# A change to a kernel

A Trainium2 kernel in raw Bass. Each change is traced through the code before it is run; then its result is given, and at the end why.

## The inputs

The reference program's inputs, by name, type and shape:

~~~text
x: float32 [32, 128, 128]
cond_1024: float32 [32, 128]
L0_cond_W_z: float32 [128, 128]
L0_cond_U_z: float32 [128, 128]
L0_cond_C_z: float32 [128, 128]
L0_cond_b_z: float32 [128]
L0_cond_W_r: float32 [128, 128]
L0_cond_U_r: float32 [128, 128]
L0_cond_C_r: float32 [128, 128]
L0_cond_b_r: float32 [128]
L0_cond_W: float32 [128, 128]
L0_cond_U: float32 [128, 128]
L0_cond_C: float32 [128, 128]
L0_cond_b: float32 [128]
L0_attn_W_in: float32 [128, 648]
L0_attn_conv_w: float32 [384, 16]
L0_attn_conv_b: float32 [384]
L0_attn_dt_bias: float32 [8]
L0_attn_A_log: float32 [8]
L0_attn_D: float32 [8]
L0_attn_init_states: float32 [8, 32, 64]
L0_attn_norm_w: float32 [256]
L0_attn_W_out: float32 [256, 128]
L0_attn_W_nl: float32 [128, 128]
L0_attn_b_nl: float32 [128]
L0_cond2_WQ_w: float32 [128, 1024]
L0_cond2_WQ_b: float32 [1024]
L0_cond2_WK_w: float32 [128, 1024]
L0_cond2_WK_b: float32 [1024]
L0_cond2_WV_w: float32 [128, 1024]
L0_cond2_WV_b: float32 [1024]
L0_cond2_WO_w: float32 [1024, 128]
L0_cond2_WO_b: float32 [128]
L0_ffn_router_kernel_DE: float32 [128, 8]
L0_ffn_kernel_gating_EDF: float32 [8, 128, 256]
L0_ffn_kernel_up_EDF: float32 [8, 128, 256]
L0_ffn_kernel_down_EFD: float32 [8, 256, 128]
L1_cond_Wx: float32 [128, 512]
L1_cond_Wh: float32 [128, 512]
L1_cond_b: float32 [512]
L1_attn_wq: float32 [128, 128]
L1_attn_bq: float32 [128]
L1_attn_wk: float32 [128, 128]
L1_attn_bk: float32 [128]
L1_attn_wv: float32 [128, 128]
L1_attn_bv: float32 [128]
L1_attn_wo: float32 [128, 128]
L1_attn_bo: float32 [128]
L1_attn_rel_bias: float32 [32, 16]
L1_cond2_Wx: float32 [128, 512]
L1_cond2_Wh: float32 [128, 512]
L1_cond2_b: float32 [512]
L1_ffn_sw1: float32 [128, 256]
L1_ffn_sw2: float32 [128, 256]
L1_ffn_sw3: float32 [256, 128]
L1_ffn_ew1: float32 [8, 128, 256]
L1_ffn_ew2: float32 [8, 128, 256]
L1_ffn_ew3: float32 [8, 256, 128]
L1_ffn_rw: float32 [128, 8]
L1_ffn_rb: float32 [8]
~~~

## The kernel

This version passes the check below. Parts that the changes do not touch are left out, as marked.

~~~python
import concourse.bass as bass
from concourse import mybir
from contextlib import ExitStack
from itertools import chain
import struct
F32 = mybir.dt.float32
F32R = mybir.dt.float32r
BF16 = mybir.dt.bfloat16
ALU = mybir.AluOpType
ACT = mybir.ActivationFunctionType
AX = mybir.AxisListType
NB, T, D = 32, 128, 128
class Signals:
# ... lines 14 to 21 left out
    def inc(self, name, *key, by=1):
        self.value[name] = self.value.get(name, 0) + by
        if self.counting:
            self.place[(name, *key)] = self.value[name]
        return self.sem(name), by
    def dma(self, name, *key):
        return self.inc(name, *key, by=16)
    def at(self, name, *key):
        if self.counting:
            return self.sem(name), 1
        return self.sem(name), self.place[(name, *key)]
# ... lines 33 to 50 left out
def bc(ap, axis, n):
    a = ap.unsqueeze(axis)
    shape = list(a.shape)
    shape[axis] = n
    return a.broadcast_to(shape)
def mm(e, out, lhsT, rhs, start, stop):
    return e.matmul(out, lhsT, rhs, start=start, stop=stop, skip_group_check=True)
# ... lines 58 to 63 left out
        last = mm(e, out[j:j + 32, o:o + 32], w[:, j:j + 32], h, False, True)
    return last
def act(e, out, in_, func, bias=0.0, scale=1.0):
    return e.activation(out, in_, func, bias=bias, scale=scale)
def stt(e, out, a, s, b, op0, op1):
    return e.scalar_tensor_tensor(out=out, in0=a, scalar=s, in1=b, op0=op0, op1=op1)
def ts(e, out, a, s1, op0, s2=None, op1=None):
    if op1 is None:
        return e.tensor_scalar(out, a, s1, None, op0)
    return e.tensor_scalar(out, a, s1, s2, op0, op1)
def red(e, out, a, op):
    return e.tensor_reduce(out, a, axis=AX.X, op=op)
# ... lines 76 to 78 left out
    return v.rearrange("(p o) -> p o", o=1)
def flat(t, un):
    return t[:, un[0]:un[0] + len(un), :].rearrange("p b t -> p (b t)")
UNITS = [list(range(i, i + 4)) for i in range(0, NB, 4)]
PAIRS = [list(range(i, i + 2)) for i in range(0, NB, 2)]
GATES = ("L0_cond_W_z", "L0_cond_W_r", "L0_cond_W", "L0_cond_U_z", "L0_cond_U_r", "L0_cond_U",
# ... lines 85 to 91 stand in the diff
A_LEAD, A_PROJ, A_VAL, A_TURN, A_OUT = 15, 31, 2, 5, 12
MIX_K, MIX_T = (0, 28), (24, 0)
ROUTE_TURN = 9
APREP_BEAT = 132
def program(nc, I, out):
    with ExitStack() as ctx:
# ... lines 98 to 107 left out
class Kernel:
    def __init__(self, nc, ctx, I, out):
        self.nc, self.ctx, self.I, self.out = nc, ctx, I, out
        self.sig = Signals(nc, ctx)
        self.at, self.inc, self.dma = self.sig.at, self.sig.inc, self.sig.dma
        sb = self.sb
# ... lines 114 to 120 stand in the diff
        self.hr = [[sb(f"hr{i}{j}", [128, 512], F32R) for j in range(2)] for i in range(4)]
        with nc.sbuf_tensor("work", [128, 74 * 256], F32) as self.work:
            pass
        self.wres = sb("wres", [128, 14, 768], F32R)
        sb("worktail", [128, 74 * 256 - 14 * 768])
        self.catt = sb("catt", [128, 36 * 256])
# ... lines 127 to 133 left out
    def sb(self, name, shape, dt=F32):
        return self.ctx.enter_context(self.nc.sbuf_tensor(name, shape, dt))
    def area(self, base, shape, dt=F32):
        n = 1
        for s in shape[1:]:
            n *= s
        words = n if dt == F32 else (n + 1) // 2
        t, at = base
        assert at + words <= t.shape[1], (at, words, t.shape)
        base[1] = at + words
        v = t[0:shape[0], at:at + words]
        if dt != F32:
            v = v.bitcast(dt)
        if len(shape) == 3:
            v = v.rearrange("p (a b) -> p a b", b=shape[2])
        elif len(shape) == 4:
            v = v.rearrange("p (a b c) -> p a b c", b=shape[2], c=shape[3])
        return v
# ... lines 152 to 179 left out
    def gpsimd(self, e):
        self.constants_pool(e)
        weave(self.gru_pool(e))
        weave(self.conv_pool(e), self.mamba_pool(e, 0), self.mamba_pool(e, 1))
        weave(self.cond2_pool(e, 0), self.cond2_pool(e, 1))
        self.mix_pool(e, 0)
        self.attn_pool(e)
# ... lines 187 to 192 stand in the diff
        self.attn_sp(e)
        self.mix_sp(e, 1)
    def lay_constants(self):
        sb = self.sb
        self.ident = sb("ident", [128, 128])
        self.identb = sb("identb", [128, 128], BF16)
# ... lines 199 to 209 left out
        self.xt = self.area([self.work, 0], [128, NB, D])
    def constants_pool(self, e):
        at, inc, then = self.at, self.inc, self.then
        then(e, e.memset(self.ident[:], 0.0), "const", "zero")
        then(e, sel(e, self.ident[:], self.ident[:], ALU.not_equal, 1.0, 0, [[-1, 128]], 1), "const", "ident")
        e.tensor_copy(self.identb[:], self.ident[:]).then_inc(*inc("const", "identb"))
# ... lines 216 to 219 left out
        ts(e, self.triq[:], self.tri[:], 0.25, ALU.mult).then_inc(*inc("const", "triq"))
    def late_constants_pool(self, e):
        inc, then = self.inc, self.then
# ... lines 223 to 240 left out
    def load_sp(self, e):
        I, dma = self.I, self.dma
        e.dma_start(self.cond[:], I["cond_1024"]).then_inc(*dma("ld.cond"))
        for i, n in enumerate(GATES):
            e.dma_start(self.gw[:, i, :], I[n]).then_inc(*dma("ld.gates"))
        for i, n in enumerate(("L0_cond_b_z", "L0_cond_b_r", "L0_cond_b")):
            e.dma_start(self.gb[:, i:i + 1], col(I[n])).then_inc(*dma("ld.gates"))
# ... lines 248 to 251 left out
    def load_x(self, e, u):
        src = self.I["x"][u * 8:u * 8 + 8].rearrange("b t d -> t b d")
        e.dma_start(self.xt[:, u * 8:u * 8 + 8, :], src).then_inc(*self.dma(f"ld.x{u}"))
    def load_pe(self, e):
        at, inc = self.at, self.inc
        e.wait_ge(*at("ld.cond"))
        e.wait_ge(*at("const", "ident"))
        e.transpose(self.bank[0][:, 0:32], self.cond[:], self.ident[0:32, 0:32]).then_inc(*inc("condt"))
        for u in range(8):
# ... lines 261 to 265 left out
            for j in range(4):
                last = e.transpose(B[:, j * 128:(j + 1) * 128], self.xt[:, 4 * u + j, :], self.ident[:])
            last.then_inc(*inc("xt", u))
    def load_act(self, e):
        at, inc = self.at, self.inc
# ... lines 271 to 273 left out
        act(e, self.condT[:], self.bank[0][:, 0:32], ACT.Copy).then_inc(*inc("condT", 1))
        act(e, self.condT2[:], self.bank[0][:, 0:32], ACT.Copy, scale=2.0).then_inc(*inc("condT", 2))
        for u in range(0, 8, 2):
            e.wait_ge(*at("xt", u))
            act(e, flat(self.X, UNITS[u]), self.bank[2 + u % 4][:], ACT.Copy).then_inc(*inc("xin.act", u))
    def load_dve(self, e):
        at, inc = self.at, self.inc
        for u in range(1, 8, 2):
            e.wait_ge(*at("xt", u))
            e.tensor_copy(flat(self.X, UNITS[u]), self.bank[2 + u % 4][:]).then_inc(*inc("xin.dve", u))
    def lay_gru(self):
        sb = self.sb
# ... lines 286 to 301 left out
    def gru_condition_pe(self, e, g, odd):
        BR, BZ = self.gru_banks(8 * g + odd)
        mm(e, BR[:, 0:256].rearrange("p (g s b) -> p g s b", g=2, s=4), self.ident[:],
           bc(self.gV[:, 1:3, :], 2, 4), True, False)
        mm(e, self.gru_parts(g, odd)[2], self.ident[:], bc(self.gV[:, 0, :], 1, 4), True, False)
    def gru_inputs_pe(self, e, g, odd):
        at = self.at
        xq = self.X[:, :, 8 * g + odd:8 * g + 8:2]
# ... lines 310 to 318 left out
        at, inc, gw = self.at, self.inc, self.gw
# ... lines 320 to 328 left out
        for _ in self.gru_inputs_pe(e, 0, 0):
# ... lines 330 to 355 left out
    def gru_warm_pe(self, e, t, n):
        B = self.gru_banks(t // 8 * 8 + 9 - t % 8 // 4)[1]
        for _ in range(n):
            mm(e, B[:, 128:512].rearrange("p (a c) -> p a c", a=3), self.identb[:], bc(self.identb[:], 1, 3), t < 4, True)
    def gru_condition_act(self, e, g, odd, bank):
        BR, BZ = self.gru_banks(8 * g + odd)
        if bank == "R":
            act(e, BR[:, 0:256].rearrange("p (g s b) -> p g s b", g=2, s=4), bc(self.gV[:, 1:3, :], 2, 4), ACT.Copy).then_inc(
                *self.inc("gru.c", g, odd, bank))
        else:
            act(e, self.gru_parts(g, odd)[2], bc(self.gV[:, 0, :], 1, 4), ACT.Copy).then_inc(*self.inc("gru.c", g, odd, bank))
    def gru_act(self, e):
        at, inc, th = self.at, self.inc, self.gth
# ... lines 369 to 384 left out
    def gru_dve(self, e):
        at, inc, gw, gb, th = self.at, self.inc, self.gw, self.gb, self.gth
        e.wait_ge(*at("ld.gates"))
        for i in (0, 1):
            ts(e, self.gn[:, i, :], gw[:, 3 + i, :], -0.125, ALU.mult)
        for i in (0, 1, 6, 7):
            ts(e, gw[:, i, :], gw[:, i, :], 0.5, ALU.mult)
        for i in (3, 4, 5):
            ts(e, gw[:, i, :], gw[:, i, :], 0.25, ALU.mult)
        ts(e, gb[:, 0:2], gb[:, 0:2], 0.5, ALU.mult).then_inc(*inc("gru.w", "w"))
        e.memset(self.gzh[:], 0.0).then_inc(*inc("gru.k", -1))
        e.memset(self.gh[1][:], 0.0).then_inc(*inc("gru.h", -1))
        for t in range(T):
# ... lines 398 to 400 left out
            stt(e, self.grh[:], th[:, 1, :], 1.0, hp, ALU.add, ALU.mult).then_inc(*inc("gru.rh", t))
            e.wait_ge(*at("gru.tz", t))
            stt(e, self.gq[:], th[:, 0, :], -1.0, hp, ALU.add, ALU.mult).then_inc(*inc("gru.q", t))
            e.wait_ge(*at("gru.hh", t))
            stt(e, self.gzh[:], th[:, 0, :], 1.0, self.ghh[:], ALU.add, ALU.mult).then_inc(*inc("gru.k", t))
# ... lines 406 to 408 left out
            stt(e, hn, self.gq[:], -0.5, self.gzh[:], ALU.mult, ALU.add).then_inc(*inc("gru.h", t))
            yield
    def gru_pool(self, e):
        at, inc = self.at, self.inc
        rest = self.late_constants_pool(e)
        for t in range(T):
            e.wait_ge(*at("gru.h", t))
# ... lines 416 to 421 stand in the diff
        self.win = sb("win", [128, 648])
        self.wout = sb("wout", [128, 2, 128])
        self.wnl = sb("wnl", [128, 128])
        self.bnl = sb("bnl", [128, 1])
        self.nw = sb("nw", [128, 2])
        self.cw = sb("cw", [128, 3, 16])
        self.cb = sb("cb", [128, 3])
        self.dtb = sb("dtb", [128, 8])
        self.alog = sb("alog", [128, 8])
        self.dcol = sb("dcol", [128, 2])
# ... lines 432 to 438 stand in the diff
        self.c0b = [ar(128, 512) for _ in range(3)]
        self.XP = [ar(128, 4, 144) for _ in range(3)]
        self.cth = [ar(128, 512) for _ in range(2)]
        c = [self.catt, 6144]
        self.adt, self.dth, self.ec, self.q1, self.q2, self.q3 = (self.area(c, [128, NB, 8]) for _ in range(6))
        self.mw = []
        for wk in range(2):
            wc = [self.catt, wk * 3072]
            m = {"E": [self.area(wc, [128, 8, 128]) for _ in range(2)], "z": [self.area(wc, [128, 256]) for _ in range(2)]}
            m |= {"xdt": ar(128, 256), "cbm": ar(128, 128), "y4": ar(128, 4, 256), "sq": self.area(c, [128, 256]),
                  "ss": ar(128, 4), "yT": ar(128, 2, 512), "tm": ar(128, 512)}
            self.mw.append(m)
    def mprep_load(self, e):
        I = self.I
        pairs = [(self.win[:], I["L0_attn_W_in"]),
# ... lines 454 to 456 left out
                 (self.cw[:], I["L0_attn_conv_w"].rearrange("(c p) k -> p c k", p=128)),
                 (self.dtb[:], bc(I["L0_attn_dt_bias"], 0, 128)),
                 (self.alog[:], bc(I["L0_attn_A_log"], 0, 128)),
                 (self.h0[:], I["L0_attn_init_states"].rearrange("(c h) q n -> (h q) c n", c=2))]
        for c in range(2):
            pairs.append((self.nw[:, c:c + 1], col(I["L0_attn_norm_w"][c * 128:c * 128 + 128])))
            for j in range(4):
                pairs.append((self.dcol[32 * j:32 * j + 32, c:c + 1],
# ... lines 465 to 470 stand in the diff
        for _ in range(T - 6):
            yield
        e.wait_ge(*self.at("ld.mamba"))
        for c in range(2):
            last = e.transpose(self.bank[1][0:64, c * 128:c * 128 + 128], self.h0[:, c, :], self.ident[:])
        last.then_inc(*self.inc("mprep.h0"))
    def mprep_act(self, e):
        for _ in range(14):
            yield
        e.wait_ge(*self.at("ld.mamba"))
        act(e, self.alog[:], self.alog[:], ACT.Exp).then_inc(*self.inc("mprep.act", "A"))
        for _ in range(T - 20):
            yield
        e.wait_ge(*self.at("mprep.h0"))
        act(e, self.h0T[:], self.bank[1][0:64, 0:256], ACT.Copy, scale=0.5).then_inc(*self.inc("mprep.act", "h0"))
    def mprep_dve(self, e):
        at, inc = self.at, self.inc
        for _ in range(8):
            yield
        e.wait_ge(*at("ld.mamba"))
        for c in range(2):
            ts(e, self.wout[:, c, :], self.wout[:, c, :], self.nw[:, c:c + 1], ALU.mult)
            yield
        self.then(e, ts(e, self.dcol[:], self.dcol[:], 0.5, ALU.mult), "mprep.dve", "D")
        e.wait_ge(*at("const", "ident"))
# ... lines 496 to 507 stand in the diff
        at, B = self.at, self.bank[0]
        e.wait_ge(*at("gru.g", T - 1))
        e.wait_ge(*at("mprep.dve", "A"))
        e.wait_ge(*at("mprep.act", "h0"))
        P = B[:, 0:256].rearrange("p (b h) -> p b h", h=8)
        for b in range(NB):
            last = mm(e, P[:, b, :], self.G[:, b, :], self.win[:, 640:648], True, True)
        last.then_inc(*self.inc("mdt.pe", "x"))
        for _ in range(12):
# ... lines 517 to 522 left out
        at = self.at
        e.wait_ge(*at("mdt.dve", "e"))
        act(e, self.q1, self.q1, ACT.Exp).then_inc(*self.inc("mdt.act", "e"))
        for _ in range(12):
# ... lines 527 to 530 left out
    def mdt_dve(self, e):
        at, then = self.at, self.then
# ... lines 533 to 535 left out
        then(e, e.tensor_tensor(x, P, bc(self.dtb[:], 1, NB), ALU.add), "mdt.dve", "x")
# ... lines 537 to 539 left out
        then(e, ts(e, z, ex, 2.0, ALU.add), "mdt.dve", "z2")
# ... lines 541 to 544 left out
        then(e, ts(e, q, ex, 1 / 19, ALU.mult, 1 / 17, ALU.add), "mdt.dve", "q")
        for k in (15, 13, 11, 9, 7, 5, 3, 1):
            then(e, e.tensor_tensor(q, q, ex, ALU.mult), "mdt.dve", "qm", k)
            then(e, ts(e, q, q, 1.0 / k, ALU.add), "mdt.dve", "qa", k)
            yield
        e.tensor_tensor(q, q, z, ALU.mult)
        then(e, ts(e, x, x, 0.0, ALU.max, 0.5, ALU.mult), "mdt.dve", "xp")
        then(e, e.tensor_tensor(x, x, q, ALU.add), "mdt.dve", "dt")
        yield
        then(e, e.tensor_tensor(a, x, bc(self.alog[:], 1, NB), ALU.mult), "mdt.dve", "ah")
        ts(e, a, a, 2.0, ALU.mult).then_inc(*self.inc("mdt.dve", "a"))
        yield
    def conv_pe(self, e):
        at, inc = self.at, self.inc
# ... lines 559 to 585 stand in the diff
        def taps_out(n):
            u, c = n // 3, n % 3
            e.wait_ge(*at("conv.taps", n))
            if u >= 4 and c == 0:
                e.wait_ge(*at(f"mw{u % 2}.pe", "y", (u - 4) // 2 * 4 + 3))
            act(e, self.cvb[u % 4][:, c, :], BT[:], ACT.Identity, bias=self.cb[:, c:c + 1]).then_inc(*inc("conv.b", n))
        def tanh(n):
            e.wait_ge(*at("conv.acc", n))
            if n >= 2:
# ... lines 595 to 600 stand in the diff
                if n:
                    taps_out(n - 1)
# ... lines 603 to 613 stand in the diff
            yield
        taps_out(n - 1)
        tanh(n - 2)
        for _ in range(4):
            yield
        tanh(n - 1)
    def conv_dve(self, e):
        at, inc = self.at, self.inc
        def silu(n):
            u, c, th = n // 3, n % 3, self.cth[n % 2]
            cv, C0 = self.cvb[u % 4], self.c0b[u % 3]
            e.wait_ge(*at("conv.th", n))
            if c < 2:
                stt(e, cv[:, c, :], th, 1.0, cv[:, c, :], ALU.add, ALU.mult).then_inc(*inc("conv.silu", n))
            else:
                if u >= 3:
# ... lines 630 to 636 stand in the diff
            for c in range(3):
                X, acc = self.XP[n % 3], self.cvb[u % 4][:, c, :].rearrange("p (b t) -> p b t", b=4)
                yield
                if n:
                    silu(n - 1)
                e.wait_ge(*at("conv.b", n))
                for k in range(NT, 16):
                    if k > NT:
# ... lines 645 to 656 stand in the diff
            e.memset(x[:, :, 0:16], 0.0).then_inc(*self.inc("conv.pad"))
        return
        yield
    def mamba_turns(self, wk, i):
        for _ in range(MAMBA_UNIT_TURNS[wk][i]):
            yield
    def mamba_pe(self, e, wk):
        at, inc = self.at, self.inc
        m, pe, dve, a = self.mw[wk], f"mw{wk}.pe", f"mw{wk}.dve", f"mw{wk}.act"
        B0, B1, B2 = self.bank[3 * wk:3 * wk + 3]
        def sums(n):
# ... lines 668 to 671 left out
            if n > 4 and n % 4 == 1:
                e.wait_ge(*at(dve, "X", n // 4 - 1))
# ... lines 674 to 677 left out
        def gate(n):
            e.wait_ge(*at(a, "ex", n, 0))
            mm(e, B1[:, 0:256], self.G[:, UNITS[wk + 2 * (n // 4)][n % 4], :], self.win[:, 0:256], True, True).then_inc(
                *inc(pe, "z", n))
        def cross(n):
# ... lines 683 to 688 left out
            for c in range(2):
                last = e.transpose(B2[:, c * 128:c * 128 + 128], cv[:, c, t_], self.ident[:])
            last.then_inc(*inc(pe, "bc", n))
        for _ in range(MAMBA_DT_TURNS):
# ... lines 693 to 701 left out
        for i in range(4):
# ... lines 703 to 706 left out
            e.wait_ge(*at("conv.silu", 3 * u + 2))
# ... lines 708 to 737 left out
            for h in range(2):
# ... lines 739 to 745 left out
                for j in (2 * h, 2 * h + 1):
                    for c in range(2):
                        last = e.transpose(B2[:, j % 2 * 256 + c * 128:j % 2 * 256 + c * 128 + 128],
                                           m["y4"][:, j, c * 128:c * 128 + 128], self.ident[:])
# ... lines 750 to 763 left out
    def mamba_act(self, e, wk):
        at, inc = self.at, self.inc
        m, pe, dve, me = self.mw[wk], f"mw{wk}.pe", f"mw{wk}.dve", f"mw{wk}.act"
        B0, B1, B2 = self.bank[3 * wk:3 * wk + 3]
        def decay(n):
            if n >= 2:
                e.wait_ge(*at(pe, "y", n - 2))
            b = UNITS[wk + 2 * (n // 4)][n % 4]
            for h in range(8):
                last = act(e, m["E"][n % 2][:, h, :], self.tri[:], ACT.Copy, scale=self.adt[:, b, h:h + 1])
# ... lines 774 to 792 left out
        for _ in range(MAMBA_DT_TURNS):
# ... lines 794 to 804 left out
        for i in range(4):
# ... lines 806 to 827 left out
            for h in range(2):
# ... lines 829 to 831 left out
                act(e, m["yT"][:, :, h * 256:h * 256 + 256].rearrange("p c (j t) -> p j c t", j=2),
                    B2[:].rearrange("p (j c t) -> p j c t", j=2, c=2), ACT.Copy).then_inc(*inc(me, "yT", i, h))
# ... lines 834 to 841 left out
            act(e, m["tm"][:], m["tm"][:], ACT.Sqrt).then_inc(*inc(me, "ts", i))
            for _ in range(3):
                yield
    def mamba_dve(self, e, wk):
        at, inc, then = self.at, self.inc, self.then
        m, pe, me, a = self.mw[wk], f"mw{wk}.pe", f"mw{wk}.dve", f"mw{wk}.act"
        B0, B1, B2 = self.bank[3 * wk:3 * wk + 3]
        def gate(n):
            z = m["z"][n % 2]
            e.wait_ge(*at(a, "z", n))
            stt(e, z, z, 1.0, B1[:, 0:256], ALU.add, ALU.mult).then_inc(*inc(me, "zz", n))
        for _ in range(MAMBA_DT_TURNS + 4):
# ... lines 854 to 857 left out
        for i in range(4):
            u = wk + 2 * i
            ub = UNITS[u]
# ... lines 861 to 863 left out
            for j in range(4):
# ... lines 865 to 868 left out
                e.wait_ge(*at(pe, "bc", n))
# ... lines 870 to 872 left out
                e.tensor_tensor(m["xdt"][:].rearrange("p (h q) -> p h q", h=8),
                                B2[:, 0:256].rearrange("p (h q) -> p h q", h=8), bc(self.dth[:, b, :], 2, 32),
# ... lines 875 to 877 left out
                e.tensor_tensor(E, E, bc(m["cbm"][:], 1, 8), ALU.mult).then_inc(*inc(me, "e", n))
# ... lines 879 to 885 left out
                then(e, e.tensor_tensor(y.rearrange("p (h q) -> p h q", h=8),
                                        B0[:, 256:512].rearrange("p (h q) -> p h q", h=8), bc(self.ec[:, b, :], 2, 32),
                                        ALU.mult), me, "yh", n)
                then(e, e.tensor_tensor(y, y, B0[:, 0:256], ALU.add), me, "y", n)
# ... lines 890 to 894 left out
            then(e, ts(e, m["ss"][:], m["ss"][:], 1 / 256, ALU.mult, 4e-5, ALU.add), me, "sm", i)
# ... lines 896 to 898 left out
            for j in range(4):
                ts(e, m["y4"][:, j, :], m["y4"][:, j, :], m["ss"][:, j:j + 1], ALU.mult).then_inc(*inc(me, "n", i, j))
# ... lines 901 to 904 left out
            then(e, ts(e, m["tm"][:], m["tm"][:], 1.0, ALU.add), me, "t1", i)
# ... lines 906 to 908 left out
            e.wait_ge(*at(a, "ts", i))
# ... lines 910 to 912 left out
            stt(e, flat(self.X, ub), B1[:], self.bnl[:], flat(self.X, ub), ALU.add, ALU.add).then_inc(*inc(me, "X", i))
            yield
    def mamba_pool(self, e, wk):
        for i in range(4):
            ub = UNITS[wk + 2 * i]
            e.wait_ge(*self.at(f"mw{wk}.dve", "X", i))
            e.tensor_tensor(flat(self.X, ub), flat(self.X, ub), flat(self.G, ub), ALU.add).then_inc(
                *self.inc(f"mw{wk}.pool", "X", i))
# ... lines 921 to 923 left out
    def lay_cond2(self):
        sb = self.sb
# ... lines 926 to 929 left out
        ar = lambda *s, dt=F32: self.area(ca, list(s), dt)
# ... lines 931 to 935 left out
        w = [self.work, 7680]
        self.WV = self.area(w, [128, 8, 128])
        self.akb = self.area(w, [128, 8, 2, 32])
        self.avb = self.area(w, [128, 8, 2, 32])
        self.wqT = self.area(w, [128, 8, 128])
        self.bqb = self.area(w, [128, 8, 128])
        self.avt = self.area(w, [64, 8, 128])
        self.wqk = [[self.hr[2 * i + h] for h in range(2)] for i in range(2)]
        w = [self.work, 0]
        ar = lambda *s, dt=F32: self.area(w, list(s), dt)
        self.cd = []
        for wk in range(2):
            self.cd.append({"KP": ar(128, 8, 4, 130), "pr": [ar(128, 512) for _ in range(5)] + [self.spare[:, 512 * wk:512 * wk + 512]], "sc": ar(128, 64, 4),
# ... lines 949 to 951 left out
    def cond2_biases_load(self, e):
        I = self.I
        e.dma_start(self.bo[:], col(I["L0_cond2_WO_b"])).then_inc(*self.dma("ld.cb"))
        for c in range(8):
            for d, n in ((self.ckc[:, 0, :], "L0_cond2_WQ_b"), (self.ckc[:, 1, :], "L0_cond2_WK_b"),
                         (self.bv, "L0_cond2_WV_b")):
                e.dma_start(d[:, c:c + 1], col(I[n][c * 128:c * 128 + 128])).then_inc(*self.dma("ld.cb"))
    def mamba_end(self, e):
        for wk in range(2):
            e.wait_ge(*self.at(f"mw{wk}.pool", "X", 3))
    def mamba_first_end(self, e):
        e.wait_ge(*self.at("mw0.pool", "X", 3))
        e.wait_ge(*self.at("conv.silu", 23))
    def cprep_load(self, e, queue):
        W = lambda n: self.I[n].rearrange("k (c m) -> k c m", c=8)
        self.mamba_first_end(e)
        if queue == "scalar":
            e.dma_start(self.WK, W("L0_cond2_WK_w")).then_inc(*self.dma("ld.cw1"))
            e.dma_start(self.WQ, W("L0_cond2_WQ_w")).then_inc(*self.dma("ld.cw3"))
        else:
            e.dma_start(self.WV, W("L0_cond2_WV_w")).then_inc(*self.dma("ld.cw2"))
            e.dma_start(self.WO, self.I["L0_cond2_WO_w"].rearrange("(c p) n -> p c n", p=128)).then_inc(
                *self.dma("ld.cw4"))
    def cprep_sp(self, e):
# ... lines 976 to 978 left out
        for c in range(8):
            for i in range(2):
                e.dma_start(self.avo[2 * c + i:2 * c + i + 1, :, :], self.avt[32 * i:32 * i + 32, c, :]).then_inc(
                    *self.dma("cprep.avo"))
# ... lines 983 to 986 left out
    def cprep_pe(self, e):
        at, inc, bank = self.at, self.inc, self.bank
# ... lines 989 to 997 left out
        for g in range(2):
            for i in range(4):
                last = e.transpose(bank[6 + g][:, i * 128:i * 128 + 128], self.WQ[:, 4 * g + i, :], self.ident[:])
# ... lines 1001 to 1025 left out
    def cprep_act(self, e):
        at, inc = self.at, self.inc
# ... lines 1028 to 1030 left out
        for g in range(2):
            e.wait_ge(*at("cprep.pe", "wq", g))
            act(e, self.wqT[:, 4 * g:4 * g + 4, :].rearrange("p c m -> p (c m)"), self.bank[6 + g][:], ACT.Copy).then_inc(
                *inc("cprep.act", "wq", g))
        yield
        def split(i):
            for h in range(2):
                act(e, self.wqk[i][h][0][:], (self.WQ, self.WK)[i][:, 4 * h:4 * h + 4, :].rearrange("p c m -> p (c m)"),
                    ACT.Copy).then_inc(*inc("cprep.act", "w", i, h))
        split(0)
        yield
        for g in range(2):
            e.wait_ge(*at("cprep.pe", "av", g))
            act(e, self.avt[:, 4 * g:4 * g + 4, :].rearrange("p c m -> p (c m)"), self.bank[1 + g][0:64, :],
                ACT.Copy).then_inc(*inc("cprep.act", "av", g))
# ... lines 1046 to 1048 left out
    def cprep_end_act(self, e):
        self.mamba_end(e)
        for B, x, name in ((self.bank[0], self.Gak, "Gak"), (self.bank[1], self.cak, "cak")):
            e.wait_ge(*self.at("cprep.pe", name))
            act(e, x.rearrange("p b (c i) -> p c i b", c=8), B[:].rearrange("p (c i b) -> p c i b", c=8, i=2),
                ACT.Copy).then_inc(*self.inc("cprep.act", name))
    def cprep_dve(self, e):
        at, inc = self.at, self.inc
# ... lines 1057 to 1061 left out
        for i in range(2):
            r = slice(64 * i, 64 * i + 64)
            for d, o, b in ((self.akb, 0, self.ckc[:, 1, :]), (self.avb, 256, self.bv[:])):
                last = e.tensor_tensor(d[r, :, i, :], self.bank[0][r, o:o + 256].rearrange("p (c b) -> p c b", c=8),
                                       bc(b[r], 2, 32), ALU.add)
        last.then_inc(*inc("cprep.dve", "akv"))
        e.tensor_copy(self.bqb, bc(self.ckc[:, 0, :], 2, 128)).then_inc(*inc("cprep.dve", "bqb"))
# ... lines 1069 to 1095 left out
    def cond2_pe(self, e, wk):
        at, inc = self.at, self.inc
# ... lines 1098 to 1100 left out
        for _ in range(COND2_LAG * wk):
# ... lines 1102 to 1106 left out
        for i in range(4):
# ... lines 1108 to 1122 left out
            if i:
                e.wait_ge(*at(a, "G", i - 1))
# ... lines 1125 to 1195 left out
    def cond2_act(self, e, wk):
        at, inc = self.at, self.inc
# ... lines 1198 to 1200 left out
        for _ in range(COND2_LAG * wk):
            yield
        e.wait_ge(*at(f"cd{wk}.pool"))
        def split(i):
            if i:
                e.wait_ge(*at(pe, "q", i - 1, 7))
            act(e, self.gr[wk][0][:], flat(self.X, UNITS[wk + 2 * i]), ACT.Copy).then_inc(*inc(a, "x", i))
        split(0)
        for i in range(4):
# ... lines 1210 to 1222 left out
            act(e, m["pr"][0][0:112], Bs[0:112, :], ACT.Copy).then_inc(*inc(a, "sT", i))
# ... lines 1224 to 1227 left out
            act(e, m["sc"].rearrange("p (b h) j -> p b j h", b=4), S4, ACT.Copy).then_inc(*inc(a, "s", i))
# ... lines 1229 to 1234 left out
            act(e, self.a0[wk], Bs[0:16, :], ACT.Copy).then_inc(*inc(a, "a0", i))
            for j in range(3):
# ... lines 1237 to 1242 left out
                act(e, m["AT"][0:48, j, :], Bt[0:48, 0:512], ACT.Copy).then_inc(*inc(a, "AT", i, j))
# ... lines 1244 to 1249 left out
            act(e, flat(self.G, un), Bs[:], ACT.Identity, bias=self.bo[:]).then_inc(*inc(a, "G", i))
            yield
    def cond2_dve(self, e, wk):
        at, inc, then = self.at, self.inc, self.then
# ... lines 1254 to 1260 left out
        for _ in range(COND2_LAG * wk):
# ... lines 1262 to 1267 left out
        for i in range(4):
# ... lines 1269 to 1296 left out
            e.tensor_tensor(sc, sc, bc(m["m"], 2, 4), ALU.subtract).then_inc(*inc(dve, "sm", i))
# ... lines 1298 to 1332 left out
    def cond2_pool(self, e, wk):
        at, inc = self.at, self.inc
# ... lines 1335 to 1343 left out
        for _ in range(COND2_LAG * wk):
            yield
        for i in range(4):
            for _ in range(30):
                yield
            for c in range(8):
# ... lines 1350 to 1360 left out
                e.tensor_tensor(av, u0, u1, ALU.add).then_inc(*inc(f"cd{wk}.pool", i, c))
                if c not in (3, 7):
                    e.wait_ge(*at(f"cd{wk}.pool", i, c))
                    e.wait_ge(*at(dve, "v", i, c, 2))
                    e.tensor_tensor(av, av, u2, ALU.add).then_inc(*inc(f"cd{wk}.pool", "att", i, c))
# ... lines 1366 to 1370 left out
        sb = self.sb
# ... lines 1372 to 1395 left out
        sb = self.sb
# ... lines 1397 to 1418 left out
    def unit_of(self, li, k):
        E = 8 + li
# ... lines 1421 to 1434 left out
    def cond2_end(self, e):
        for wk in range(2):
            e.wait_ge(*self.at(f"cd{wk}.act", "G", 3))
    def weight_load(self, e, li, x):
        I = self.I
# ... lines 1440 to 1443 left out
        for dst, src in ((w[:, 0:256], g), (w[:, 256:512], u),
                         (w[:, 512:768].rearrange("p (c d) -> p c d", c=2), d.rearrange("(c f) d -> f c d", c=2))):
            e.dma_start(dst, src).then_inc(*self.dma(f"ld.we{x}", li))
    def lstm_load(self, e, li):
        I, n = self.I, ("L1_cond", "L1_cond2")[li]
        wx, wh = (I[n + x].rearrange("k (g e) -> k g e", g=4) for x in ("_Wx", "_Wh"))
        b = I[n + "_b"].rearrange("(g e) -> g e", g=4)
        for to, of in ((slice(0, 2), slice(0, 2)), (slice(2, 3), slice(3, 4)), (slice(3, 4), slice(2, 3))):
            e.dma_start(self.lw[:, to, :], wx[:, of, :]).then_inc(*self.dma("ld.lstm", li))
            e.dma_start(self.lw[:, 4 + to.start:4 + to.stop, :], wh[:, of, :]).then_inc(*self.dma("ld.lstm", li))
            e.dma_start(self.b4[to, :], b[of]).then_inc(*self.dma("ld.lstm", li))
    def mix_early_sp(self, e, li):
        I = self.I
        e.dma_start(self.rw[li][:], I[("L0_ffn_router_kernel_DE", "L1_ffn_rw")[li]]).then_inc(*self.dma("ld.rw", li))
        if li:
            e.dma_start(self.rb[:], bc(I["L1_ffn_rb"], 0, 128)).then_inc(*self.dma("ld.rb"))
            e.wait_ge(*self.at("l.dve", "h", 0, T - 1))
        self.lstm_load(e, li)
    def mix_sp(self, e, li):
        at, dma, E = self.at, self.dma, 8 + li
# ... lines 1464 to 1469 left out
        def gate(u, x):
# ... lines 1471 to 1474 left out
            e.dma_start(self.Wb[n % 4], bc(self.wdr[u % 2][x], 0, 128)).then_inc(*dma(f"wb{n % 4}", li, n))
        def store(u):
            e.wait_ge(*at("m.act", "og", u))
            o = self.out[:, 16 * u:16 * u + 16, :].rearrange("b (i t) d -> t b i d", t=4)
            for q in range(4):
                e.dma_start(o[q], self.og[32 * q:32 * q + 32, :].rearrange("p (i d) -> p i d", d=128)).then_inc(*dma("out", u))
# ... lines 1481 to 1483 left out
        for u in range(8):
# ... lines 1485 to 1487 left out
            e.dma_start(self.wdr[u % 2], self.WT[u % 2]).then_inc(*dma("wdr", li, u))
# ... lines 1489 to 1501 left out
        inc, lw = self.inc, self.lw
# ... lines 1503 to 1510 left out
        at, inc, then = self.at, self.inc, self.then
# ... lines 1512 to 1539 left out
        at, inc = self.at, self.inc
# ... lines 1541 to 1564 left out
        for _ in range(2):
# ... lines 1566 to 1575 left out
    def lstm_step_dve(self, e, li, t):
        at, inc, th, pq = self.at, self.inc, self.lth, self.lpq
# ... lines 1578 to 1581 left out
        stt(e, th[:, 96:128], pq[:, 32:64], 0.5, pq[:, 0:32], ALU.mult, ALU.add).then_inc(*inc("l.dve", "D", li, t))
# ... lines 1583 to 1585 left out
        stt(e, self.lh[:, t % 4, :], th[:, 128:160], 1.0, self.ltc[:], ALU.add, ALU.mult).then_inc(*inc("l.dve", "h", li, t))
# ... lines 1587 to 1622 left out
    def route_turn_act(self, e, li, u):
# ... lines 1624 to 1626 left out
        act(e, self.WT[u % 2], self.bank[7][0:8, :], ACT.Copy).then_inc(*self.inc("m.act", "WT", li, u))
    def route_max_dve(self, e, li, u):
        at, inc, then = self.at, self.inc, self.then
# ... lines 1630 to 1637 left out
        else:
            then(e, e.tensor_copy(pr, P), n, "pr", li, u)
            then(e, red(e, m1, pr, ALU.max), n, "max", li, u)
            e.tensor_tensor(pr, pr, bc(m1, 2, 8), ALU.subtract).then_inc(*inc(n, "sub", li, u))
    def route_top_dve(self, e, li, u):
        at, inc, then = self.at, self.inc, self.then
# ... lines 1644 to 1673 left out
    def route_weight_dve(self, e, li, u):
        at, inc, then = self.at, self.inc, self.then
# ... lines 1676 to 1684 left out
        e.tensor_tensor(f1, f1, f2, ALU.add).then_inc(*inc(n, "W", li, u))
        yield
    def unit_split_act(self, e, li, u):
# ... lines 1688 to 1691 left out
        act(e, self.tokens(self.gr[u % 2][0][:]), self.chunk(self.G, u), ACT.Copy).then_inc(*self.inc("m.act", "gr", li, u))
    def unit_split_dve(self, e, li, u):
        d = self.gr[u % 2]
        e.wait_ge(*self.at("m.act", "gr", li, u))
        e.tensor_tensor(self.tokens(d[1][:]), self.chunk(self.G, u), self.tokens(d[0][:].bitcast(F32)), ALU.subtract).then_inc(
# ... lines 1697 to 1706 left out
        last = [n for n in range(max(k - 3, 0), k) if other(n) == other(k)]
        return (self.bank[0], self.bank[4]) if other(k) else (self.bank[2], self.bank[3]), last[-1] if last else None
    def mix_pe(self, e, li):
        at, inc, E = self.at, self.inc, 8 + li
# ... lines 1711 to 1719 left out
        for beat, k, t in self.beats(li):
# ... lines 1721 to 1729 left out
            if k is not None:
# ... lines 1731 to 1742 left out
                mm3(e, BG[:], [p[:, fc * 128:fc * 128 + 128] for p in w], b, True, True).then_inc(*inc("m.pe", "G", li, k))
# ... lines 1744 to 1766 left out
        for _ in prep:
            pass
    def silu_act(self, e, li, k):
        at = self.at
        e.wait_ge(*at("m.pe", "G", li, k))
# ... lines 1772 to 1775 left out
    def mix_act(self, e, li):
        at, inc, E = self.at, self.inc, 8 + li
# ... lines 1778 to 1787 left out
        for beat, k, t in self.beats(li):
# ... lines 1789 to 1802 left out
            if 0 <= j < 16 * E:
# ... lines 1804 to 1806 left out
                act(e, self.hr[j % 4][0][:], self.hh[j % 4], ACT.Copy).then_inc(*inc("m.act", "h", li, j))
# ... lines 1808 to 1820 left out
            if li and d % (2 * E) == 2 * E - 1 and 0 <= u < 8:
# ... lines 1822 to 1824 left out
                act(e, self.og, self.bank[7][:], ACT.Copy).then_inc(*inc("m.act", "og", u))
            if beat >= APREP_BEAT:
                next(prep, None)
        for _ in prep:
# ... lines 1829 to 1836 left out
    def mix_dve(self, e, li):
        at, inc, E = self.at, self.inc, 8 + li
# ... lines 1839 to 1852 left out
        for beat, k, t in self.beats(li):
# ... lines 1854 to 1884 left out
            if d % (2 * E) == 2 * E - 1 and 0 <= u < 8:
# ... lines 1886 to 1889 left out
                e.tensor_tensor(self.tokens(self.ot) if li else Xu, Xu, O, ALU.add).then_inc(*inc("m.dve", "x", li, u))
# ... lines 1891 to 1907 left out
        for _ in prep:
            pass
    def mix_pool(self, e, li):
        at, inc = self.at, self.inc
# ... lines 1912 to 1915 left out
        for t in range(T):
            e.wait_ge(*at("l.dve", "h", li, t))
            e.tensor_copy(self.G[:, :, t], self.lh[:, t % 4, :]).then_inc(*inc("l.pool", "h", li, t))
# ... lines 1919 to 1921 left out
        for _ in fill:
# ... lines 1923 to 1956 left out
    def aprep_load(self, e):
        I = self.I
        for dst, src in ([(self.araw[:, i, :], I["L1_attn_w" + c]) for i, c in enumerate("qkvo")] +
# ... lines 1960 to 1963 left out
            e.dma_start(dst, src).then_inc(*self.dma("ld.attn"))
    def aprep_pe(self, e):
        at, inc, B = self.at, self.inc, self.bank[7]
# ... lines 1967 to 1985 left out
    def aprep_act(self, e):
        at, inc, B = self.at, self.inc, self.bank[7]
# ... lines 1988 to 1993 left out
        for g in range(8):
# ... lines 1995 to 1997 left out
            act(e, d, B[:].rearrange("p (q h) -> p h q", h=16), ACT.Copy).then_inc(*inc("aprep.act", "b", g))
            yield
    def aprep_dve(self, e):
        at, inc, then, rel, relb = self.at, self.inc, self.then, self.rel, self.relb
# ... lines 2002 to 2014 left out
        e.tensor_tensor(self.ab[:, 3:4], self.ab[:, 3:4], self.bank[7][:, 0:1], ALU.add).then_inc(*inc("aprep.dve", "bo"))
# ... lines 2016 to 2025 left out
        at, inc, bank = self.at, self.inc, self.bank
# ... lines 2027 to 2097 left out
    def attn_act(self, e):
        at, inc = self.at, self.inc
        B2, M0, M1 = self.bank[2:4], self.bank[6], self.bank[7]
        for s, n2, n1, pair in self.attn_slots():
# ... lines 2102 to 2130 left out
            if u is not None:
# ... lines 2132 to 2134 left out
                act(e, self.anT, self.bank[7][:].bitcast(BF16)[0:48, 512:768], ACT.Copy).then_inc(*inc("at.act", "nT", u))
# ... lines 2136 to 2139 left out
    def attn_dve(self, e):
        at, inc, then = self.at, self.inc, self.then
        B1, B2, BV, nm = self.bank[0:2], self.bank[2:4], self.bank[4:6], self.anm
        self.attn_begin(e)
        for s, n2, n1, pair in self.attn_slots():
            if n2 is not None:
# ... lines 2146 to 2149 left out
                e.tensor_tensor(self.aP[n2 % 4].rearrange("p h q -> p (h q)"), B2[n2 % 2][:],
                                self.bT[:, 4 * g:4 * g + 4, :].rearrange("p h q -> p (h q)"), ALU.add).then_inc(
# ... lines 2152 to 2170 left out
            if u is not None:
                Xu = flat(self.X, PAIRS[u])
                e.wait_ge(*at("at.pe", "wo", u))
                stt(e, Xu, BV[u % 2][:, 0:256], self.ab[:, 3:4], Xu, ALU.add, ALU.add).then_inc(*inc("at.dve", "x", u))
    def afill_pool(self, e):
        inc, then = self.inc, self.then
# ... lines 2177 to 2193 left out
        at, inc, then = self.at, self.inc, self.then
# ... lines 2195 to 2218 left out
    def attn_sp(self, e):
        at, dma = self.at, self.dma
        for u in range(16):
            if u == 2:
                e.wait_ge(*at("at.pool", "fill"))
                e.dma_start(self.azero.rearrange("p h t -> (p h) t"), self.anT).then_inc(*dma("at.z"))
# ... lines 2225 to 2228 left out
            for i in range(2):
                e.wait_ge(*at("at.act", "qk"[i], u))
                for row in range((1, 3)[i]):
                    e.dma_start(sc[i][row].rearrange("d h t -> h d t"), self.aq[i][:, 0, :]).then_inc(*dma("at.scr", u))
            for i in range(2):
                e.wait_ge(*at("at.pool", "qk", u, i))
                for row, q in ((3, 1), (4, 1), (5, 2)) if i else ((1, 1), (2, 2)):
                    e.dma_start(sc[i][row].rearrange("d h t -> h d t"), self.aq[i][:, q, :]).then_inc(*dma("at.scr", u))
            if u == 0:
                e.wait_ge(*at("at.pool", "fill"))
            if u >= 4:
                e.wait_ge(*at("at.z"))
                e.wait_ge(*at("at.pe", "t", 8 * (u - 4) + 7))
                e.dma_start(Q[48:51], self.azero).then_inc(*dma(f"at.qk{y}", u))
            e.wait_ge(*at("at.scr", u))
            for dst, s, row, n in ((K, 1, 0, 6), (Q, 0, 0, 3), (Q, 0, 3, 2), (Q, 0, 5, 1)):
                src = sc[s][0:n].rearrange("q d h t -> (q d) h t")
                e.dma_start(dst[8 * row:8 * (row + n)], src).then_inc(*dma(f"at.qk{y}", u))
# ... lines 2247 to 2285 left out
~~~

## The check

Each version is built for the chip and then run in the instruction-level simulator with its race detector on. The run must end, and the outputs must be finite and agree with the reference within bounds. A version can fail by a data race, a semaphore race, a deadlock, NaN or inf, wrong values, a read of memory that it has not written, or a refusal by the build. The simulator fills memory that was never written with NaN and refuses most reads of bytes that still belong to an earlier tile.

## Change 1, to the kernel above

~~~diff
--- before.py
+++ after.py
@@ -85,7 +85,7 @@
          "L0_cond_C_z", "L0_cond_C_r", "L0_cond_C")
 EXPERTS = (("L0_ffn_kernel_gating_EDF", "L0_ffn_kernel_up_EDF", "L0_ffn_kernel_down_EFD"),
            ("L1_ffn_ew1", "L1_ffn_ew2", "L1_ffn_ew3"))
-NT = 6
+NT = 12
 COND2_LAG = 22
 MAMBA_DT_TURNS = 6
 MAMBA_UNIT_TURNS = ((8, 1, 1, 1), (22, 1, 1, 1))
@@ -114,7 +114,7 @@
         self.X = sb("X", [128, NB, T])
         self.G = sb("G", [128, NB, T])
         self.bank = [ctx.enter_context(nc.psum_tensor(f"B{i}", [128, 512], F32)) for i in range(8)]
-        with nc.sbuf_tensor("spare", [128, 3072], F32) as self.spare:
+        with nc.sbuf_tensor("spare", [128, 5120], F32) as self.spare:
             pass
         self.wr = [[sb(f"wr{i}{j}", [128, 768], F32R) for j in range(2)] for i in range(2)]
         self.gr = [[sb(f"gr{i}{j}", [128, 512], F32R) for j in range(2)] for i in range(2)]
@@ -187,6 +187,7 @@
         self.mix_pool(e, 1)
     def sync(self, e):
         self.load_sp(e)
+        self.conv_sp(e)
         self.cprep_sp(e)
         self.mix_early_sp(e, 0)
         self.mix_sp(e, 0)
@@ -416,6 +417,12 @@
             ts(e, self.G[:, :, t], self.gh[t % 2][:], 0.5, ALU.mult).then_inc(*inc("gru.g", t))
             if t > 4:
                 next(rest, None)
+            if t in (60, 64, 68):
+                x = t - 60
+                e.wait_ge(*at("mprep.dve", "id32"))
+                e.tensor_tensor(self.tap[:, x * NT // 4:(x + 4) * NT // 4, :], bc(self.id32[:], 1, NT),
+                                bc(self.cwp[:, x:x + 4, :].rearrange("p x m -> p (x m)"), 2, 32), ALU.mult).then_inc(
+                    *inc("conv.tap"))
             yield
     def lay_mamba(self):
         sb = self.sb
@@ -432,7 +439,11 @@
         self.dg = sb("dg", [128, 2, 128])
         self.h0 = sb("h0", [128, 2, 64])
         self.h0T = sb("h0T", [64, 256])
-        self.tap = self.area([self.work, 74 * 256 - 3 * NT * 128], [128, 3 * NT, 128])
+        self.cwp = sb("cwp", [128, 12, NT // 4])
+        self.id32 = sb("id32", [128, 32])
+        self.tap = self.area([self.work, 74 * 256 - 96 * NT], [128, 3 * NT, 32])
+        w = [self.spare, 0]
+        self.XR = [self.area(w, [128, 16, 127 + NT // 4]) for _ in range(2)]
         w = [self.work, 0]
         ar = lambda *s, dt=F32: self.area(w, list(s), dt)
         self.cvb = [ar(128, 3, 512) for _ in range(4)]
@@ -465,6 +476,9 @@
                               bc(I["L0_attn_D"][4 * c + j:4 * c + j + 1], 0, 32)))
         for c in range(3):
             pairs.append((self.cb[:, c:c + 1], col(I["L0_attn_conv_b"][c * 128:c * 128 + 128])))
+        taps = I["L0_attn_conv_w"].rearrange("(x r) k -> r x k", r=32)
+        for g in range(4):
+            pairs.append((self.cwp[32 * g:32 * g + 32, :, :], taps[:, :, NT // 4 * g:NT // 4 * (g + 1)]))
         for d, s in pairs:
             e.dma_start(d, s).then_inc(*self.dma("ld.mamba"))
     def mprep_pe(self, e):
@@ -496,12 +510,9 @@
         for c in range(2):
             ts(e, self.dg[:, c, :], self.ident[:], self.dcol[:, c:c + 1], ALU.mult)
             yield
-        for c in range(3):
-            for k in range(NT):
-                if c + k == 0:
-                    e.wait_ge(*at("xt", 7))
-                ts(e, self.tap[:, c * NT + k, :], self.ident[:], self.cw[:, c, k:k + 1], ALU.mult)
-                yield
+        red(e, self.id32[:], self.ident[:].rearrange("p (j m) -> p m j", j=4), ALU.add).then_inc(*inc("mprep.dve", "id32"))
+        for _ in range(6):
+            yield
         e.wait_ge(*at("mprep.act", "A"))
         ts(e, self.alog[:], self.alog[:], -1.0, ALU.mult).then_inc(*inc("mprep.dve", "A"))
     def mdt_pe(self, e):
@@ -559,27 +570,31 @@
         BI, BT = self.bank[6], self.bank[7]
         e.wait_ge(*at("gru.g", T - 1))
         e.wait_ge(*at("mprep.dve", "A"))
-        n = 0
-        for u in range(8):
-            for c in range(3):
-                X = self.XP[n % 3]
-                if n:
-                    e.wait_ge(*at("conv.x", n - 1))
-                mm(e, BI[:], self.win[:, 256 + c * 128:384 + c * 128], flat(self.G, UNITS[u]), True, True).then_inc(
-                    *inc("conv.in", n))
-                yield
-                yield
-                e.wait_ge(*at("conv.x", n))
-                if n:
-                    e.wait_ge(*at("conv.b", n - 1))
-                for k in range(NT):
-                    last = mm(e, BT[:], self.tap[:, c * NT + k, :], X[:, :, 1 + k:129 + k], k == 0, k == NT - 1)
-                    if k == 2:
-                        yield
-                last.then_inc(*inc("conv.taps", n))
-                yield
-                n += 1
-            yield
+        e.wait_ge(*at("conv.tap"))
+        def inputs(n):
+            if n:
+                e.wait_ge(*at("conv.x", n - 1))
+            mm(e, BI[:], self.win[:, 256 + n % 3 * 128:384 + n % 3 * 128], flat(self.G, UNITS[n // 3]), True, True).then_inc(
+                *inc("conv.in", n))
+        inputs(0)
+        yield
+        for n in range(24):
+            if n < 23:
+                inputs(n + 1)
+            yield
+            e.wait_ge(*at(f"conv.r{n % 2}", n))
+            if n:
+                e.wait_ge(*at("conv.b", n - 1))
+            for m in range(NT // 4):
+                for j in range(4):
+                    last = mm(e, BT[32 * j:32 * j + 32, :], self.tap[:, NT // 4 * (4 * (n % 3) + j) + m, :],
+                              self.XR[n % 2][:, 4 * j:4 * j + 4, m:m + 128], m == 0, m == NT // 4 - 1)
+                if m < NT // 4 - 1:
+                    yield
+            last.then_inc(*inc("conv.taps", n))
+            yield
+            if n % 3 == 2:
+                yield
     def conv_act(self, e):
         at, inc = self.at, self.inc
         BI, BT = self.bank[6], self.bank[7]
@@ -595,6 +610,15 @@
                 e.wait_ge(*at("conv.silu", n - 2))
             act(e, self.cth[n % 2], self.cvb[n // 3 % 4][:, n % 3, :], ACT.Tanh, scale=0.5).then_inc(*inc("conv.th", n))
         e.wait_ge(*at("conv.pad"))
+        def inputs(n):
+            e.wait_ge(*at("conv.in", n))
+            if n >= 3:
+                e.wait_ge(*at("conv.acc", n - 3))
+                e.wait_ge(*at(f"conv.r{(n - 3) % 2}", n - 3))
+            act(e, self.XP[n % 3][:, :, 16:144], BI[:].rearrange("p (b t) -> p b t", b=4), ACT.Copy).then_inc(
+                *inc("conv.x", n))
+        inputs(0)
+        yield
         n = 0
         for u in range(8):
             for c in range(3):
@@ -603,11 +627,8 @@
                 if n >= 2:
                     tanh(n - 2)
                 yield
-                e.wait_ge(*at("conv.in", n))
-                if n >= 3:
-                    e.wait_ge(*at("conv.acc", n - 3))
-                act(e, self.XP[n % 3][:, :, 16:144], BI[:].rearrange("p (b t) -> p b t", b=4), ACT.Copy).then_inc(
-                    *inc("conv.x", n))
+                if n < 23:
+                    inputs(n + 1)
                 for _ in range(3):
                     yield
                 n += 1
@@ -630,7 +651,7 @@
                     e.wait_ge(*at(f"mw{(u - 3) % 2}.pe", "y", (u - 3) // 2 * 4 + 3))
                 stt(e, C0[0:64, :], th[64:128, :], 1.0, cv[64:128, c, :], ALU.add, ALU.mult).then_inc(*inc("conv.silu", "C"))
                 stt(e, cv[0:64, c, :], th[0:64, :], 1.0, cv[0:64, c, :], ALU.add, ALU.mult).then_inc(*inc("conv.silu", n))
-        for _ in range(4):
+        for _ in range(5):
             yield
         n = 0
         for u in range(8):
@@ -645,12 +666,23 @@
                         e.wait_ge(*at("conv.acc", n, k - 1))
                     stt(e, acc, X[:, :, 1 + k:129 + k], self.cw[:, c, k:k + 1], acc, ALU.mult, ALU.add).then_inc(
                         *(inc("conv.acc", n, k) if k < 15 else inc("conv.acc", n)))
-                    if (15 - k) % 3 == 0 and k < 15:
+                    if k < 15:
                         yield
                 n += 1
             yield
         silu(n - 1)
         yield
+    def conv_sp(self, e):
+        for n in range(24):
+            e.wait_ge(*self.at("conv.x", n))
+            if n >= 2:
+                e.wait_ge(*self.at("conv.taps", n - 2))
+            else:
+                e.wait_ge(*self.at("conv.pad"))
+            for g in range(4):
+                for j in range(4):
+                    e.dma_start(self.XR[n % 2][32 * g:32 * g + 32, 4 * j:4 * j + 4, :],
+                                self.XP[n % 3][32 * j:32 * j + 32, :, 1 + NT // 4 * g:128 + NT // 4 * (g + 1)]).then_inc(*self.dma(f"conv.r{n % 2}", n))
     def conv_pool(self, e):
         e.wait_ge(*self.at("xt", 7))
         for x in self.XP:
~~~

### Trace

**Step 1. Inventory, in diff order.**
- `NT` 6 to 12: twelve taps go to the PE, and k = 12..15 stay on DVE.
- `spare` grows from 3072 to 5120 words; it is a released region that later tensors cover.
- `conv_sp` is inserted between `load_sp` and `cprep_sp`.
- `gru_pool`: at t = 60, 64, 68 it writes `tap` and increments `conv.tap`.
- `lay_mamba`: new `cwp` [128,12,3] and `id32` [128,32]; `tap` becomes [128,36,32]; `XR` is two of [128,16,130] in `spare`.
- `mprep_load`: four loads into `cwp` on `ld.mamba`.
- `mprep_dve`: the `tap` loop and its `xt` 7 wait go; a reduce into `id32` and six yields come.
- `conv_pe`: inputs run one ahead, and the taps become 12 matmuls into quadrants of bank 7.
- `conv_act`: inputs run one ahead, with a new wait on `conv.r`.
- `conv_dve`: 5 initial yields, and a yield after each k < 15.
- `conv_sp`: 16 SBUF-to-SBUF DMAs per n on `conv.r0`/`conv.r1`.

**Step 2. Space.** `XR` takes 2·16·130 = 4160 words of 5120. `wr` is 4·768 = 3072 and `gr` 4·512 = 2048, together 5120, so `spare` covers exactly these. In `work`: `cvb` 6144, `c0b` 1536, `XP` 1728, `cth` 1024, two `mw` sets of 2948, which sum to 16328. `tap` starts at 18944 − 1152 = 17792, so nothing overlaps. Permanent growth is 36 + 32 words, 272 bytes a partition; the full total cannot be formed.

**Step 3. Is the tap matrix right?** `id32[p,m]` sums `ident[p,32j+m]` over j, giving 1 where p % 32 = m. `cwp[32g+r,x,m]` = w[32x+r, 3g+m], with both DMA sides [32,12,3]. At t = 60 the destination is `tap[:,0:12]`, at 64 `12:24`, at 68 `24:36`; both inputs are [128,12,32]. Slot 3x+m matches the reader's `NT // 4 * (4 * (n % 3) + j) + m`. The shapes and values agree.

**Step 4. Is the data operand right?** `XR[32g+r,4j+b,s]` = `XP[32j+r,b,1+3g+s]`, source slice 1+3g to 131+3g, length 130; for g = 3 it ends at 140 of 144. The matmul reads `m:m+128`, m up to 2, ending at 130. That gives offset 1+k with k = 3g+m, the old offset. DVE continues with k = 12..15, ending at 144. All 16 (g, j) blocks are written, so no NaN byte is read. Dim 0 alone steps partitions.

**Step 5. Does one group's start flag destroy another's?** Four groups are open together in bank 7. The Trainium skill's PSUM page says that the first matmul clears bits over the bank in only the quadrants written. `BT[32 * j:32 * j + 32, :]` is one quadrant for each j; N = 512 fp32 fits a bank. The column tile follows from output partition 0/32/64/96, and the printed helper already writes `out[j:j + 32, ...]`. Each quadrant starts at m = 0 and accumulates at m = 1, 2.

**Step 6. Who orders `id32`, `cwp` and `tap`?** DVE passes `ld.mamba` before the reduce, and Pool waits for `mprep.dve` `id32`, so both Pool inputs have landed. PE waits `conv.tap`, whose unkeyed place is the last value, 3. The reduce sits near DVE turn 12 and Pool needs it at t = 60. `mprep_dve` reaches the `A` wait at turn 8+2+2+6 = 18, while Act issues its Exp at turn 14. The dropped `xt` 7 wait is still in `load_dve` (u = 7), and `tap` lies beyond `xt`, words 0..4095.

**Step 7. Can `conv.r` be met by mixed increments?** DMA completion is not FIFO, so only full counts prove anything. Batch n adds 16·16 = 256: n = 0 ends at 256 on `conv.r0`, n = 2 at 512, n = 22 at 3072. Batch n+2 is issued after `conv.taps` n, which follows PE's wait for the full `conv.r` n. Act's wait on batch n−3 has the same protection, since batch n−1 needs `conv.taps` n−3. No two batches of one parity are in flight together.

**Step 8. Buffer reuse.** `XP[n%3]` is rewritten after `conv.acc` n−3 and `conv.r` n−3: DVE and DMA readers are both covered. `XR[n%2]` is rewritten after `conv.taps` n−2, and the PE finishes matmuls in program order. Padding is covered by `conv.pad` at n = 0, before n = 2 reads `XP[2]`. Bank 6: `inputs(n+1)` waits `conv.x` n. Bank 7: taps n wait `conv.b` n−1. DVE reads `XP` after `conv.b` n, which follows `conv.x` n through the DMA.

**Step 9. Does `XR` collide with other tenants of `spare`?** The first write follows `conv.x` 0, hence PE's `gru.g` T−1. `XR[1]` spans words 2080..4159, over part of `wr[1][0]`, `wr[1][1]`, `gr[0]` and part of `gr[1][0]`. `cond2_act` writes `gr[wk][0]` after `cd{wk}.pool`. On the Pool queue, the weave with `mamba_pool` precedes `cond2_pool`, and mamba's last units wait for `conv.silu`, itself after the taps. `mamba_first_end` also waits `conv.silu` 23 for the cprep loads. Hidden early uses of these tensors cannot be excluded; no printed line shows one.

**Step 10. Cycles within conv.** First trip: PE inputs 0, Act `conv.x` 0, SP batch 0; PE inputs 1 needs only `conv.x` 0; taps 0; Act `inputs(1)`; `taps_out(0)` at iteration 1. Middle n = 10: Act does `taps_out(9)`, `tanh(8)` (DVE acc 8, needing `conv.b` 8 and th 7, both older), then `inputs(11)` with acc 8 and batch 8 done. Last: n = 23 issues no input, and `taps_out(23)`, `tanh(22)`, `tanh(23)` drain. SP needs nothing later than `conv.x` n and taps n−2. No cycle appears.

**Step 11. Does the one-turn shift lock against mamba?** Yields per unit: PE 3·4+1 = 13 before and after; Act 13; DVE 13. All three conv streams are shifted by one turn. Mamba's first PE wait on `conv.silu` 2 needs taps 3 (via `taps_out(3)` then `tanh(2)`). These end at PE turn 16 before, 17 now. Mamba's printed turns are 6+8 = 14, so omitted lines already supplied at least two more. Whether they supply three is not printed. The opposite waits (conv on mamba `y`) gain slack.

**Step 12. Weighing.** Arithmetic, operands, reuse and semaphores all close. The riskiest new access is the DMA refill of `XR`, closed by `e.wait_ge(*self.at("conv.taps", n - 2))` with PE's wait on `conv.r`. The remaining risks are the omitted turn slack in the weave and unseen users of `gr`/`wr`. Neither yields a shown fault, so a pass is expected.

Verdict before the run: it passes the check (chance of passing: 76 in 100).

### Result

The version passed the check. It also gave the right result on a Trainium2 chip.

## Why change 1 passed

A near version failed with a semaphore race:

~~~text
SemaphoreRace: PE (I-3496) waits for semaphore $130 s_conv.r >= 256, which can be met by SP (I-35621) (incremented it to 16), SP (I-35622) (incremented it to 32), SP (I-35623) (incremented it to 48), SP (I-35624) (incremented it to 64), SP (I-35625) (incremented it to 80), SP (I-35626) (incremented it to 96), SP (I-35627) (incremented it to 112), SP (I-35628) (incremented it to 128), SP (I-35629) (incremented it to 144), SP (I-35630) (incremented it to 160), SP (I-35631) (incremented it to 176), SP (I-35632) (incremented it to 192), SP (I-35633) (incremented it to 208), SP (I-35634) (incremented it to 224), SP (I-35635) (incremented it to 240), SP (I-35636) (incremented it to 256) and also b [cut]
~~~

From that version to this one:

~~~diff
--- before.py
+++ after.py
@@ -583,5 +583,5 @@
                 inputs(n + 1)
             yield
-            e.wait_ge(*at("conv.r", n))
+            e.wait_ge(*at(f"conv.r{n % 2}", n))
             if n:
                 e.wait_ge(*at("conv.b", n - 1))
@@ -615,5 +615,5 @@
             if n >= 3:
                 e.wait_ge(*at("conv.acc", n - 3))
-                e.wait_ge(*at("conv.r", n - 3))
+                e.wait_ge(*at(f"conv.r{(n - 3) % 2}", n - 3))
             act(e, self.XP[n % 3][:, :, 16:144], BI[:].rearrange("p (b t) -> p b t", b=4), ACT.Copy).then_inc(
                 *inc("conv.x", n))
@@ -683,5 +683,5 @@
                 for j in range(4):
                     e.dma_start(self.XR[n % 2][32 * g:32 * g + 32, 4 * j:4 * j + 4, :],
-                                self.XP[n % 3][32 * j:32 * j + 32, :, 1 + NT // 4 * g:128 + NT // 4 * (g + 1)]).then_inc(*self.dma("conv.r", n))
+                                self.XP[n % 3][32 * j:32 * j + 32, :, 1 + NT // 4 * g:128 + NT // 4 * (g + 1)]).then_inc(*self.dma(f"conv.r{n % 2}", n))
     def conv_pool(self, e):
         e.wait_ge(*self.at("xt", 7))
~~~

The weakest point is the completion count of the refill of `XR`. Each batch is 4·4 = 16 DMAs of 16, so 256. In the near version all batches raised one `s_conv.r`. For n = 1, `conv_sp` waits only for `conv.x` 1 and `conv.pad`, so batch 1 can be in flight while batch 0 is unfinished. PE's wait for 256 can then be filled partly by batch 1 while `XR[0]` is incomplete.

The message shows that wait and the sixteen increments up to 256; its tail is cut, so that batch 1's increments follow is likely, not printed.

The Trainium skill's DMA page gives the rule: completion is not FIFO, and two DMAs in flight on one semaphore can satisfy an earlier wait too soon.

Here `self.dma(f"conv.r{n % 2}", n)` separates neighbours. Within one parity, SP waits on `self.at("conv.taps", n - 2)`, and PE issues taps n−2 only after `e.wait_ge(*at(f"conv.r{n % 2}", n))` for n−2. The semaphore therefore stands at the full earlier total before the next batch adds to it. Act's wait on batch n−3 is safe likewise, since batch n−1 needs taps n−3.

The trace in hindsight. The forecast was right. Step 7 decided it: 256 per batch, 512 after n = 2, 3072 after n = 22, and no two batches of one parity in flight. Steps 9 and 11 left doubts on unprinted lines, early users of `gr`/`wr` and the turn slack against mamba; the simulator pass shows neither a race nor a deadlock there, and the chip run gave the right result.

To carry over. When a stream of DMA batches alternates between two buffers with two batches in flight, check that each buffer has its own semaphore and that a new batch is issued only after something that waited for the full count of the previous batch on it.
